# A change to a kernel

A Trainium2 kernel in raw Bass. Each change is traced through the code before it is run; then its result is given, and at the end why.

## The inputs

The reference program's inputs, by name, type and shape:

~~~text
L0_attn_hidden_states: float32 [16, 256, 128]
L0_attn_Wq: float32 [128, 128]
L0_attn_bq: float32 [128]
L0_attn_Wk: float32 [128, 128]
L0_attn_bk: float32 [128]
L0_attn_Wv: float32 [128, 128]
L0_attn_bv: float32 [128]
L0_attn_Wfq: float32 [128, 128]
L0_attn_bfq: float32 [128]
L0_attn_Wfk: float32 [128, 128]
L0_attn_bfk: float32 [128]
L0_ffn_norm_scale: float32 [128]
L0_ffn_gate_w: float32 [32, 128]
L0_ffn_gate_b: float32 [32]
L0_ffn_w1: float32 [32, 256, 128]
L0_ffn_b1: float32 [32, 256]
L0_ffn_w2: float32 [32, 128, 128]
L0_ffn_b2: float32 [32, 128]
~~~

## The kernel

This version passes the check below. Parts that the changes do not touch are left out, as marked.

~~~python
from contextlib import ExitStack
import concourse.bass as bass
from concourse import mybir
P = 128
H = 128
NTOK = 4096
NTILE = NTOK // P
NCHUNK = 2
CT = NTILE // NCHUNK
NE = 32
TOPK = 4
PAIRS = CT * TOPK
GT = 4
EW = 3 * H
ST = -(-(CT * TOPK + NE - 1) // (2 * GT)) * 2 * GT
NG = ST // GT
GW = GT * H
SLOTS = ST * P
# ... lines 19 to 24 left out
NRG = CT // GT
# ... lines 26 to 28 left out
NGF = NCHUNK * NG
# ... lines 30 to 35 left out
STORE_LAG = 6
# ... lines 37 to 39 left out
ACT = mybir.ActivationFunctionType
F32 = mybir.dt.float32
# ... lines 42 to 47 stand in the diff
        body(k, k % 2, k // 2)
    for first, stop, run in ((lead, cut or n, body), (cut or n, n, late)):
# ... lines 50 to 58 left out
def wait_count(eng, sem, count):
    if not isinstance(count, int) or count > 0:
        eng.wait_ge(sem, count)
def build(nc, x, wq, bq, wk, bk, wvT, bv, wfqT, bfq, wfkT, bfk,
          nscale, gwT, gate_b, w12T, b1, b2, out, xs, ys):
    with ExitStack() as ctx:
        def sb(name, shape, dt=F32):
            return ctx.enter_context(nc.sbuf_tensor(name, shape, dt))
# ... lines 67 to 76 stand in the diff
        swish = sb("swish", [P, 2, GW])
        hid = sb("hid", [P, 2, GW])
        hidT = sb("hidT", [P, 2, GW])
        yrow = sb("yrow", [P, 2, GW])
# ... lines 81 to 83 left out
        before = sb("before", [P, P], BF16)
        ones = sb("ones", [P, P], BF16)
# ... lines 86 to 94 left out
        gw = sb("gw", [P, NE])
        gb_f = sb("gb_f", [96, NE])
# ... lines 97 to 103 stand in the diff
        wq_s = sb("wq_s", [P, H])
        wk_s = sb("wk_s", [P, H])
        wfq_s = sb("wfq_s", [P, H])
        wfk_s = sb("wfk_s", [P, H])
# ... lines 108 to 114 stand in the diff
        dif = sb("dif", [P, CT])
        var = sb("var", [P, CT])
        vq = sb("vq", [P, 2 * CT])
        rs = sb("rs", [P, 2 * CT])
        nshift = sb("nshift", [P, CT])
# ... lines 120 to 137 left out
        pos = sb("pos", [P, PAIRS], I32)
        pos_a = sb("pos_a", [P, PAIRS], I32)
        pos_b = sb("pos_b", [P, PAIRS], I32)
        row = sb("row", [P, NCHUNK * PAIRS], I32)
        dlog = sb("dlog", [P, PAIRS])
        elog = sb("elog", [P, PAIRS])
# ... lines 144 to 150 stand in the diff
        ssum = sb("ssum", [P, 2, 4])
        vext = sb("vext", [P, 2, 2, H + 2])
        qT = hidT[:, 1].rearrange("p (s n) -> p s n", s=2)
        kvd = sb("kvd", [P, 2, KVW])
        weightsT = [[glulin[:, 0].rearrange("p s n -> p (s n)"), glulin[:, 1].rearrange("p s n -> p (s n)")],
                    [xT[:].rearrange("p s n -> p (s n)"), hidT[:].rearrange("p s n -> p (s n)")]]
        drec = sb("drec", [P, 2, NHEAD])
# ... lines 158 to 165 stand in the diff
        SPAN = PS[0:NE, 4, 2:3]
        BASE = PS[:, 4, 4:4 + NE]
        EID = PS[0:1, 4, 64:64 + ST]
        EXPERT = PS[:, 7, 384:384 + NE]
        WTOP = [PS[:, 5, 256 + c * PAIRS:256 + (c + 1) * PAIRS] for c in range(NCHUNK)]
        KV = PS[:, 6, 0:H + 2]
        CTX = PS[:, 7, 0:2 * KVW].rearrange("p (a n) -> p a n", a=2)
        x_loaded = [sem(f"x_loaded{g}") for g in range(NRG)]
# ... lines 174 to 189 left out
        u_done = sem("u_done")
        u2_done = sem("u2_done")
# ... lines 192 to 196 left out
        b2_done = sem("b2_done")
        b2_added = sem("b2_added")
        uT_done = sem("uT_done")
# ... lines 200 to 214 left out
        scattered = [sem(f"scattered{c}") for c in range(NCHUNK)]
        xrow_loaded = [sem(f"xrow_loaded{r}") for r in range(2)]
# ... lines 217 to 223 stand in the diff
        swish_ready = sem("swish_ready")
        hid_ready = sem("hid_ready")
        hidT_ready = sem("hidT_ready")
        yrow_ready = sem("yrow_ready")
# ... lines 228 to 250 left out
        attn_done = sem("attn_done")
        based = sem("based")
# ... lines 253 to 259 stand in the diff
        ZW = PAIRS // 2 * H
        NZ = SLOTS * H // (P * ZW)
# ... lines 262 to 264 left out
        def w1_pair(k):
            return W[:, bass.ds(k * (2 * EW), 2 * EW)].rearrange("p (e n) -> p e n", n=EW)[:, :, 0:2 * H]
        block = ctx.enter_context(nc.Block())
        @block.sync
        def _(sp):
# ... lines 270 to 273 left out
            sp.dma_start(scale_col[:], nscale).then_inc(router_loaded, 16)
            sp.dma_start(gw[:], gwT).then_inc(router_loaded, 16)
            sp.dma_start(gb_f[:], gate_b.partition_broadcast(96)).then_inc(router_loaded, 16)
            for r in range(3):
                sp.dma_start(b1_f[NE * r:NE * r + NE, :], b1).then_inc(b_loaded, 16)
            for k in range(TOPK):
                sp.dma_start(b2_s[NE * k:NE * k + NE, :], b2).then_inc(b_loaded, 16)
            sp.wait_ge(zero_ready, 1)
            for c in range(NCHUNK):
# ... lines 283 to 286 left out
                if c == 0:
# ... lines 288 to 290 left out
                    sp.dma_start(W[:], w12T).then_inc(w_loaded, 16)
                    for dst, src in ((wq_s, wq), (wk_s, wk), (wfq_s, wfqT), (wfk_s, wfkT)):
                        sp.dma_start(dst[:], src).then_inc(attn_loaded, 16)
                    sp.dma_start(qkvW[:, 2 * H:3 * H], wvT).then_inc(attn_loaded, 16)
                    sp.dma_start(bqk_s[:, 0:1], bq).then_inc(attn_loaded, 16)
                    sp.dma_start(bqk_s[:, 1:2], bk).then_inc(attn_loaded, 16)
                    for n, src in enumerate((bfq, bfk, bv)):
                        sp.dma_start(abias_f[:, n * H:(n + 1) * H], src.partition_broadcast(96)).then_inc(attn_loaded, 16)
                    sp.wait_ge(bias_ready, 2)
                    for q in range(3):
                        sp.dma_start(b1_3[q:q + 1, :].rearrange("o (e n) -> o e n", n=2 * H),
# ... lines 302 to 310 stand in the diff
                    sp.dma_start(ys_v[c][bass.ds(k, 1)].rearrange("g p n -> (g p) n"), yrow[:, r, :])\
                        .then_inc(yrow_stored[r], 16)
                lead = STORE_LAG + 2
                held = {1: (NG - 5, NG - 4), 2: (NG - 3,), 3: (NG - 2,), 4: (NG - 1,)}
                for c in range(NCHUNK):
                    if c:
                        store(c - 1, NG - STORE_LAG, (NG - STORE_LAG) % 2)
                    sp.wait_ge(scattered[c], 16 * PAIRS * (f + 1))
                    for k in range(lead):
                        load(c, k, k % 2)
                        if k >= STORE_LAG:
                            store(c, k - STORE_LAG, (k - STORE_LAG) % 2)
                        for n in held.get(k, ()) if c else ():
                            store(c - 1, n, n % 2)
                    with sp.Fori(0, (NG - lead) // 2) as i:
# ... lines 326 to 332 left out
            for c in range(NCHUNK):
                for g in range(NCG):
                    sp.wait_ge(b2_added, NCHUNK + c + 1)
                    done = PAIRS * (NCHUNK + c) + CG * TOPK * (g + 1)
                    sp.wait_ge(combined, done - TOPK if done == PAIRS * NPHASE else done)
# ... lines 338 to 341 left out
            sp.wait_ge(combined, PAIRS * NPHASE)
            sp.dma_start(out_v[NTILE // CG - 1][:, CG - 1], X[:, (NTILE - 1) * H:NTILE * H]).then_inc(out_stored, 16)
            sp.wait_ge(out_stored, 16 * (NCHUNK * NCG + 1))
        @block.gpsimd
        def _(pool):
            made = [0]
            def step(ins):
                made[0] += 1
                ins.then_inc(const_step, 1)
# ... lines 351 to 385 left out
            for q in range(NRG):
# ... lines 387 to 391 left out
                with nc.allow_low_precision(reason="sums of at most one 1, then of at most four"):
# ... lines 393 to 396 left out
                    if q < NRG - 1:
                        pool.wait_ge(mask_ready, q + 1)
                        wait_count(pool, tsum_ready, q)
                        g.tensor_tensor(halves[:], m[:, 0:2 * NE], m[:, 2 * NE:4 * NE], ALU.add).then_inc(halves_ready, 1)
                        pool.wait_ge(halves_ready, q + 1)
# ... lines 402 to 416 stand in the diff
                if 20 <= i < 32 and (i - 20) % 3 == 0:
                    pool.wait_ge(mask_ready, NRG + (i - 20) // 3 + 1)
                elif i == 31:
                    pool.wait_ge(counted, NCHUNK)
                elif i == 33:
                    pool.wait_ge(based, 2 * NCHUNK)
                elif i == 35:
# ... lines 424 to 428 left out
                elif i == 58:
                    pool.wait_ge(b2_done, 1)
                elif i == 61:
                    pool.wait_ge(b2_added, 1)
            def keep_to_attention(c, i):
                ph = NCHUNK + c
                k, part = divmod((i - 9 - 2 * c) * 355 // 100, 10)
# ... lines 436 to 439 left out
                elif i == 47 or i == 49:
                    pool.wait_ge(logits_done, ph * NRG + (i - 45) // 2)
                elif 53 <= i < 53 + 2 * NRG and i % 2:
                    pool.wait_ge(mask_ready, ph * NRG + (i - 51) // 2)
                elif i == 61:
                    pool.wait_ge(counted, ph + 1)
            def keep_to_b2(i):
                if i == 16:
                    pool.wait_ge(b2_copied, 4 * NCHUNK)
                elif i == 20 or i == 24:
# ... lines 450 to 461 stand in the diff
                        pool.wait_ge(rows_ready, GT)
                    for k in range(TOPK):
                        if c:
                            keep_to_experts(ph // NCHUNK, 0, t * TOPK + k)
                        elif ph:
                            keep_to_attention(1, t * TOPK + k)
                        else:
# ... lines 469 to 476 stand in the diff
                for r in range(2):
                    pool.wait_ge(yrow_stored[r], 16 * (NG // 2) * (ph + 1))
# ... lines 479 to 481 left out
                for t in range(CT):
                    if ph and t % CG == 0:
                        pool.wait_ge(combined, PAIRS * (ph - 1) + TOPK * (t + CG))
# ... lines 485 to 504 left out
        def _(act):
# ... lines 506 to 509 left out
            def route(ph, n):
# ... lines 511 to 522 stand in the diff
                    act.wait_ge(router_loaded, 16 * NROUTER)
                for q in range(NRG):
                    Q = ph * NRG + q
                    act.wait_ge(uT_done, Q + 1)
                    wait_count(act, logits_done, Q - 1)
# ... lines 528 to 533 stand in the diff
                    if t in SCALAR_TILES:
                        act.wait_ge(u_done, CT // 2 * ph + SCALAR_TILES.index(t) + 1)
                    else:
                        act.wait_ge(u2_done, CT // 2 * ph + VECTOR_TILES.index(t) + 1)
                    a.activation(xt, xt, ACT.Identity, scale=bscale[:, t:t + 1], bias=bshift[:, t:t + 1])\
                        .then_inc(base_done, 1)
# ... lines 540 to 617 stand in the diff
                    for j in range(4):
                        step(i * 4 + (8 + j), j % 2, i * 2 + (8 + j) // 2)
                seam()
                for k in range(NG + 3, NG + 8):
                    step(k, k % 2, k // 2)
                with act.Fori(0, (NGF - NG - 8) // 4) as i:
# ... lines 624 to 626 left out
            def attention(c, n):
# ... lines 628 to 630 left out
                def norm_rows(k, s):
                    wait_count(act, qkv_turned, k + (a0 - 1))
                    for i in range(2):
                        t = k * 2 + i
                        a.activation(arow[:, s, i * H:(i + 1) * H], X[:, bass.ds((t + c * CT) * H, H)], ACT.Identity,
                                     scale=rs[:, bass.ds(t, 1)], bias=nshift[:, bass.ds(t, 1)]).then_inc(arow_ready, 1)
                def step(k, r, m):
                    s = 1 - r
                    if live(k, -1, NB):
                        norm_rows(k + 1, s)
                    if live(k, 0, NB):
                        act.wait_ge(qkv_turned, k + (a0 + 1))
                        a.activation(aT[:, r, :], PS[:, 0, 0:2 * H], ACT.Copy).then_inc(aT_ready, 1)
                    if live(k, 2, NB):
                        act.wait_ge(qkv_turned, k + (a0 + 1))
                        wait_count(act, ctx_kv_done, k + (b0 - 2))
                        a.activation(qT[:, r, :], PS[:, 1, 0:2 * H], ACT.Copy).then_inc(qT_ready, 1)
                    if live(k, 1, NB):
                        act.wait_ge(nmax_ready, k + n0)
                        wait_count(act, ctx_kv_done, k + (b0 - 2))
                        for i in range(4):
                            a.activation(esm[:, s, i, :], PS[:, 2 + 2 * s + i // 2, (i % 2) * H:(i % 2 + 1) * H], ACT.Exp,
                                         bias=nmax[:, s, i:i + 1], accum_out=ssum[:, s, i:i + 1]).then_inc(esm_ready, 1)
                    if c == 0 and live(k, 1, NB):
                        act.wait_ge(srec_ready, k + n0)
                        for i in range(2):
                            a.activation(vext[:, s, i, 0:H], PS[:, 2 + 2 * s + i, 2 * H:3 * H], ACT.Copy,
                                         scale=vext[:, s, i, H:H + 1]).then_inc(v_copied, 1)
# ... lines 659 to 662 left out
            def shifted_w1(k, r, m):
                act.wait_ge(shift_done, k + 1)
                a.activation(w1_pair(k), TP[r].rearrange("p (e n) -> p e n", e=2), ACT.Copy).then_inc(w_ready, 1)
            sweep(act, 0, NE // 2, 0, shifted_w1)
            def add_b2(f):
                for c in range(NCHUNK):
                    act.wait_ge(b2_turned, f * NCHUNK + c + 1)
                    for i in range(2):
# ... lines 671 to 676 stand in the diff
                route(NCHUNK + c, NCHUNK + 2 * c + 1)
# ... lines 678 to 680 left out
        def _(dve):
# ... lines 682 to 687 left out
            def stats(t, c):
                v.bn_stats(st[:, bass.ds(t * 6, 6)], X[:, bass.ds(t * H, H)]).then_inc(stats_done[c], 1)
            def normalise(c, done, n, rows):
# ... lines 691 to 702 left out
                link(v.reciprocal(rs[:], vq[:]))
                v.scalar_tensor_tensor(nshift[:], sum2[:], -0.5, rs[:, rows], ALU.mult, ALU.mult)\
                    .then_inc(norm_ready, 1)
            def route(ph, n, between=None):
                c = ph % NCHUNK
                normalise(c, 1 if ph < NCHUNK else 3, n, slice(CT, 2 * CT))
# ... lines 709 to 719 stand in the diff
                if ph == 0:
# ... lines 721 to 724 left out
                for q in range(NRG):
                    Q = ph * NRG + q
                    tiles = range(q * GT, (q + 1) * GT)
                    dve.wait_ge(logits_done, Q + 1)
# ... lines 729 to 838 left out
            class Combine:
                def __init__(self, t, r, m, c, f):
                    self.t, self.r, self.m, self.c, self.f, self.ph = t, r, m, c, f, f * NCHUNK + c
                def add(self, j):
# ... lines 843 to 847 left out
                    xt = X[:, bass.ds(t * H + self.c * CT * H, H)]
                    v.scalar_tensor_tensor(xt, YG[:, bass.ds(t * TOPK + j, 1), :].rearrange("p o h -> p (o h)"),
                                           wtop[:, bass.ds(t * TOPK + (self.c * PAIRS + j), 1)], xt,
                                           ALU.mult, ALU.add).then_inc(combined, 1)
                def stats(self):
# ... lines 853 to 859 stand in the diff
                    def add(j):
                        if adding:
                            adding.add(j)
                    add(0)
                    if live(k, 1, NGF):
                        dve.wait_ge(multiplied, k + m0)
                        wait_count(dve, swish_ready, k + (g0 - 2))
                        v.tensor_scalar(glu[:, s, :].rearrange("p (q f) -> p q f", q=GT), h1[:, 0],
                                        LIMIT, None, ALU.min).then_inc(glu_ready, 1)
                    add(1)
                    if live(k, 1, NGF):
                        wait_count(dve, hid_ready, k + (g0 - 2))
                        v.tensor_scalar(lin[:, s, :].rearrange("p (q f) -> p q f", q=GT), h1[:, 1],
                                        -LIMIT, LIMIT, ALU.max, ALU.min).then_inc(lin_ready, 1)
                    add(2)
                    if live(k, 1, NGF):
# ... lines 876 to 882 stand in the diff
                    if adding and f == 0:
                        adding.stats()
# ... lines 885 to 895 left out
                for k in range(COMB_A + 2 * CTA, NGF + 1):
                    step(k, k % 2)
# ... lines 898 to 903 stand in the diff
                if ph == NPHASE - 1:
                    pairs[-1:] = [(stop - 2,), (stop - 1,)]
                for tiles in pairs:
                    t0, n = tiles[0], len(tiles)
                    ending = ph == NPHASE - 1 and t0 == CT - 1
                    for t in tiles:
                        dve.wait_ge(gathered[t % 2], 16 * (TOPK * ((ph * CT + t) // 2 + 1) - ending))
                    if t0 > first:
                        dve.wait_ge(combined, PAIRS * ph + TOPK * (t0 - 2))
                    for k in range(TOPK):
                        for t in tiles:
                            if k:
                                dve.wait_ge(combined, PAIRS * ph + TOPK * t0 + n * (k - 1) + t - t0 + 1)
# ... lines 917 to 919 left out
                            part = PS[:, bank, t % GT * H:(t % GT + 1) * H]
                            w = c * PAIRS + t * TOPK + k
                            v.scalar_tensor_tensor(part if k < TOPK - 1 else xt, YG[:, t * TOPK + k, :], wtop[:, w:w + 1],
                                                   part if k else xt, ALU.mult, ALU.add).then_inc(combined, 1)
                    if ph < NCHUNK:
                        for t in (t0, t0 + 1):
                            dve.wait_ge(combined, PAIRS * ph + TOPK * (t0 + 2) - 2 + t % 2 + 1)
# ... lines 927 to 1013 left out
            def add_b2(f):
# ... lines 1015 to 1026 left out
                for c in range(NCHUNK):
# ... lines 1028 to 1030 left out
                    v.tensor_tensor(xc, xc, PS[:, b:b + 4, :].rearrange("p b n -> p (b n)"), ALU.add).then_inc(b2_added, 1)
# ... lines 1032 to 1050 left out
        def _(pe):
            te = nc.tensor
            def turn(dst, src, n):
                for q in range(n):
                    last = te.transpose(dst[:, q * P:(q + 1) * P], src[:, q * H:(q + 1) * H], ident[:])
                return last
            def route(ph):
                c = ph % NCHUNK
                def turned(q):
# ... lines 1060 to 1067 stand in the diff
                    for i in range(GT):
                        te.matmul(LOG[q % 2][:, i * NE:(i + 1) * NE], tT[:, q % 2, i * P:(i + 1) * P], gw[:],
# ... lines 1070 to 1072 left out
                    te.matmul(LOG[q % 2].rearrange("p (t e) -> p t e", e=NE), parts_on[:],
                              gb_p[:].rearrange("p (o e) -> p o e", o=1).broadcast_to([96, GT, NE]), start=False, stop=True)\
                        .then_inc(logits_done, 1)
                def rank(q):
                    pe.wait_ge(mask_ready, ph * NRG + q + 1)
# ... lines 1078 to 1081 left out
                    if q == NRG - 1:
                        for i in range(GT):
                            last = te.matmul(CNT, own[i], ones[:, 0:1], start=False, stop=(i == GT - 1))
                        last.then_inc(counted, 1)
# ... lines 1086 to 1091 left out
                    if q < NRG - 1:
                        pe.wait_ge(tsum_ready, ph * (NRG - 1) + q + 1)
# ... lines 1094 to 1113 left out
                te.matmul(EID, ones[0:NE, 0:1], ended[:], start=True, stop=True).then_inc(eid_done, 1)
            def experts(f):
                g0 = f * NGF
                def experts_of(g):
                    _, es = nc.values_load_multi_w_load_instructions(
# ... lines 1119 to 1132 stand in the diff
                    wait_count(pe, glu_ready, n + (g0 - 1))
                    wait_count(pe, lin_ready, n + (g0 - 1))
                    for q in range(GT):
                        h1 = H1[r][:, q * 2 * H:(q + 1) * 2 * H]
# ... lines 1137 to 1196 stand in the diff
                def step(k, r, m):
                    s = 1 - r
                    if live(k, 1, NB):
                        pe.wait_ge(aT_ready, k + n0)
                        wait_count(pe, v_copied, (k + (n0 - 2)) * 2)
                        for i in range(2):
                            o = PS[:, 2 + 2 * s + i, 0:3 * H]
                            te.matmul(o, parts_on[:], abias_p[:], start=True, stop=False)
                            te.matmul(o, aT[:, s, i * P:(i + 1) * P], qkvW[:], start=False, stop=True)
                    if live(k, 0, NB):
                        pe.wait_ge(arow_ready, (k + (n0 + 1)) * 2)
                        wait_count(pe, aT_ready, k + n0)
                        last = turn(PS[:, 0, :], arow[:, r, :], 2)
                        if not live(k, 2, NB):
                            last.then_inc(qkv_turned, 1)
                    if live(k, 2, NB):
                        pe.wait_ge(esm_ready, (k + (n0 - 1)) * 4)
                        wait_count(pe, qT_ready, k + (n0 - 2))
                        for i in range(2):
                            last = te.transpose(PS[:, 1, i * P:(i + 1) * P], esm[:, r, 2 * i, :], ident[:])
                        last.then_inc(qkv_turned, 1)
                    if live(k, 3, NB):
                        pe.wait_ge(kvd_ready, (k + (n0 - 2)) * 2)
                        pe.wait_ge(qT_ready, k + (n0 - 2))
                        wait_count(pe, attn_done, k + (n0 - 3))
                        for i in range(2):
                            last = te.matmul(CTX[:, i, :], qT[:, s, i * P:(i + 1) * P], kvd[:, s, :],
                                             start=True, stop=True)
                        if not live(k, 2, NB):
                            last.then_inc(ctx_kv_done, 1)
                    if live(k, 2, NB):
                        pe.wait_ge(v_copied, (k + (n0 - 1)) * 2)
                        wait_count(pe, kvd_ready, (k + (n0 - 2)) * 2)
                        for i in range(2):
                            last = te.matmul(KV, esm[:, r, 2 * i + 1, :], vext[:, r, i, :], start=(i == 0), stop=(i == 1))
                        last.then_inc(ctx_kv_done, 1)
# ... lines 1233 to 1242 left out
            for n, wf in enumerate((wfq_s, wfk_s)):
                last = te.matmul(PS[0:96, 7, n * H:(n + 1) * H], bqk_s[:, n:n + 1].broadcast_to([P, 96]), wf[:],
                                 start=True, stop=True)
            last.then_inc(fold_done, 1)
            def add_b2(f):
                for c in range(NCHUNK):
# ... lines 1249 to 1251 left out
                    for b in range(NRG):
                        last = turn(PS[:, b, :], place[:, b * GW:(b + 1) * GW], GT)
                    last.then_inc(b2_turned, 1)
                for c in range(NCHUNK):
                    for i in range(2):
                        pe.wait_ge(b2_copied, 2 * (f * NCHUNK + c) + i + 1)
                        for t in range(CT // 2):
                            last = te.matmul(PS[:, (0 if c else 4) + 2 * i + t // GT, t % GT * H:(t % GT + 1) * H],
                                             weightsT[c][i][:, t * P:(t + 1) * P], b2_s[:], start=True, stop=True)
                    last.then_inc(b2_done, 1)
# ... lines 1262 to 1277 left out
            for f in range(2):
                pe.wait_ge(route_done, (f + 1) * NCHUNK)
                pe.wait_ge(rows_ready, CT * (f + 1) * NCHUNK)
# ... lines 1281 to 1287 stand in the diff
                    pe.wait_ge(bias_ready, 3)
                    for c in range(NCHUNK):
# ... lines 1290 to 1294 left out
def kernel(L0_attn_hidden_states, L0_attn_Wq, L0_attn_bq, L0_attn_Wk, L0_attn_bk, L0_attn_Wv, L0_attn_bv,
# ... lines 1296 to 1306 left out
    laid = [
# ... lines 1308 to 1312 left out
        ("w12T", np.concatenate([w1.transpose(3, 0, 2, 1).reshape(H, NE, 2 * H), arr["w2"].transpose(2, 0, 1)],
                                axis=2).reshape(H, NE * EW)),
# ... lines 1315 to 1323 left out
    xs = [nc.dram_tensor(f"xs{c}", (SLOTS, H), F32, kind="Internal").ap() for c in range(NCHUNK)]
# ... lines 1325 to 1328 left out
~~~

## The check

Each version is built for the chip and then run in the instruction-level simulator with its race detector on. The run must end, and the outputs must be finite and agree with the reference within bounds. A version can fail by a data race, a semaphore race, a deadlock, NaN or inf, wrong values, a read of memory that it has not written, or a refusal by the build. The simulator fills memory that was never written with NaN and refuses most reads of bytes that still belong to an earlier tile.

## Change 1, to the kernel above

~~~diff
--- before.py
+++ after.py
@@ -42,6 +42,7 @@
 BF16 = mybir.dt.bfloat16
 I32 = mybir.dt.int32
 U32 = mybir.dt.uint32
+U16 = mybir.dt.uint16
 X_AXIS = mybir.AxisListType.X
 def sweep(eng, lead, n, tail, body, cut=None, late=None, steps=2):
     for k in range(lead):
@@ -67,10 +68,11 @@
         def sem(name):
             return ctx.enter_context(nc.semaphore(name))
         X = sb("X", [P, NTILE * H])
-        U = sb("U", [P, NTILE * H])
+        U = sb("U", [P, CT * H])
+        planes = sb("planes", [P, NTILE * 2 * H], U16)
         W = sb("W", [P, NE * EW])
         YG = sb("YG", [P, PAIRS, H])
-        xrow = sb("xrow", [P, 2, GW])
+        xP = sb("xP", [P, 2, 2 * GW], U16)
         xT = sb("xT", [P, 2, GW])
         glulin = sb("glulin", [P, 2, 2, GW])
         glu, lin = glulin[:, 0], glulin[:, 1]
@@ -97,7 +99,7 @@
         gb_r = sb("gb_r", [96, NE])
         gb_p = sb("gb_p", [96, NE], BF16)
         b1_f = sb("b1_f", [96, 2 * H])
-        b1_r = sb("b1_r", [96, 2 * H])
+        b1_r = swish[0:96, 0, 0:2 * H]
         b1_p = sb("b1_p", [96, 2 * H], BF16)
         b1_3 = sb("b1_3", [3, NE * 2 * H], BF16)
         b2_s = sb("b2_s", [P, H])
@@ -108,7 +110,7 @@
         bqk_s = sb("bqk_s", [P, 2])
         qkvW = sb("qkvW", [P, 3 * H])
         abias_f = sb("abias_f", [96, 3 * H])
-        abias_r = sb("abias_r", [96, 3 * H])
+        abias_r = swish[0:96, 1, 0:3 * H]
         abias_p = sb("abias_p", [96, 3 * H], BF16)
         st = sb("st", [P, NTILE * 6])
         sum2 = sb("sum2", [P, CT])
@@ -144,7 +146,7 @@
         esum = sb("esum", [P, CT])
         erec = sb("erec", [P, CT])
         wtop = sb("wtop", [P, NCHUNK * PAIRS])
-        arow = sb("arow", [P, 2, 2 * H])
+        arow = glu
         aT = hidT[:, 0].rearrange("p (s n) -> p s n", s=2)
         nmax = sb("nmax", [P, 2, 4])
         esm = swish[:].rearrange("p s (a h) -> p s a h", a=4)
@@ -158,8 +160,8 @@
         PS = ctx.enter_context(nc.psum_tensor("PS", [P, 8, 512], F32))
         TP = [PS[:, 0, :], PS[:, 1, :]]
         H1 = [PS[:, 2:4, :].rearrange("p a n -> p (a n)"), PS[:, 4:6, :].rearrange("p a n -> p (a n)")]
-        HT = PS[:, 6, :]
-        YP = PS[:, 7, :]
+        HT = [PS[:, 0, :], PS[:, 6, :]]
+        YP = [PS[:, 7, :], PS[:, 1, :]]
         LOG = [PS[:, 2, 0:GT * NE], PS[:, 5, 0:GT * NE]]
         RANK = PS[:, 3, :]
         CNT = PS[0:NE, 4, 0:1]
@@ -217,7 +219,8 @@
         turned = sem("turned")
         xT_ready = sem("xT_ready")
         multiplied = sem("multiplied")
-        seam_turned = sem("seam_turned")
+        lifted = sem("lifted")
+        planes_ready = sem("planes_ready")
         seam_multiplied = sem("seam_multiplied")
         glu_ready = sem("glu_ready")
         lin_ready = sem("lin_ready")
@@ -253,7 +256,7 @@
         out_stored = sem("out_stored")
         x_v = x.rearrange("(c t p) h -> c p t h", c=NCHUNK, p=P)
         out_v = out.rearrange("(g t p) h -> g p t h", t=CG, p=P)
-        xs_v = [a.rearrange("(g p q) h -> g p (q h)", p=P, q=GT) for a in xs]
+        xs_v = [a.bitcast(U16).rearrange("(g r) n -> g r n", r=GW) for a in xs]
         ys_v = [a.rearrange("(g p q) h -> g p (q h)", p=P, q=GT) for a in ys]
         ZN = 8 * H
         zero = YG[:, 0:8, :].rearrange("p (o a) h -> p o (a h)", o=1)
@@ -302,9 +305,9 @@
                                      b1_p[NE * q:NE * q + NE, :]).then_inc(b1_spread, 16)
             def experts(f):
                 def load(c, k, r):
-                    t0 = f * (NGF + 3) + c * NG
-                    wait_count(sp, turned, k + (t0 - 4 if c == 0 and isinstance(k, int) and k < 2 else t0 - 1))
-                    sp.dma_start(xrow[:, r, :], xs_v[c][bass.ds(k, 1)].rearrange("g p n -> (g p) n"))\
+                    wait_count(sp, xT_ready, k + (f * NGF + c * NG - 1))
+                    sp.dma_start_transpose(xP[:, r, :].rearrange("p (w n) -> p w n", w=2),
+                                           xs_v[c][bass.ds(k, 1)].rearrange("g r n -> (g r) n"))\
                         .then_inc(xrow_loaded[r], 16)
                 def store(c, k, r):
                     sp.wait_ge(yrow_ready, k + (f * NGF + c * NG + 1))
@@ -402,15 +405,17 @@
                         g.tensor_tensor(tsum[:, q * NE:(q + 1) * NE], halves[:, 0:NE], halves[:, NE:2 * NE], ALU.add)\
                             .then_inc(tsum_ready, 1)
             def keep_to_experts(f, c, i):
-                k, part = divmod((36 * i + (2750 if c else -100)) // 10, 10)
+                k, part = divmod((36 * i + (2380 if c else -100)) // 10, 10)
                 if k < 1:
                     return
                 if part >= 7 and k < NGF:
                     pool.wait_ge(xT_ready, f * NGF + k + 1)
                 elif part >= 5 and k >= 3:
                     pool.wait_ge(hidT_ready, f * NGF + k - 2)
+                elif part >= 2 and k >= 3:
+                    pool.wait_ge(turned, f * NGF + k - 2)
                 elif part >= 2:
-                    pool.wait_ge(turned, f * (NGF + 3) + k + 1)
+                    pool.wait_ge(xT_ready, f * NGF + k)
                 elif k > 1:
                     pool.wait_ge(multiplied, f * (NGF + 4) + k - 1)
             def keep_to_front(i):
@@ -450,12 +455,12 @@
                     pool.wait_ge(b2_done, NCHUNK + (i - 16) // 4)
             def scatter(ph):
                 c = ph % NCHUNK
-                pool.wait_ge(u_done, CT // 2 * (ph + 1))
-                pool.wait_ge(u2_done, CT // 2 * (ph + 1))
                 pool.wait_ge(rows_ready, CT * ph + (GT if ph else 1))
                 if ph < NCHUNK:
                     pool.wait_ge(filled[c], 16 * NZ)
                 for t in range(CT):
+                    if t % GT == 0:
+                        pool.wait_ge(planes_ready, NRG * ph + t // GT + 1)
                     if t and t % GT == 0:
                         pool.wait_ge(rows_ready, CT * ph + t + GT)
                     elif ph == 0 and t == 1:
@@ -469,8 +474,8 @@
                             keep_to_front(t * TOPK + k)
                         i = c * PAIRS + t * TOPK + k
                         pool.indirect_dma_start(
-                            out=xs[c], out_offset=bass.IndirectOffsetOnAxis(ap=row[:, i:i + 1], axis=0),
-                            in_=U[:, (c * CT + t) * H:(c * CT + t + 1) * H], in_offset=None,
+                            out=xs[c].bitcast(U16), out_offset=bass.IndirectOffsetOnAxis(ap=row[:, i:i + 1], axis=0),
+                            in_=planes[:, (c * CT + t) * 2 * H:(c * CT + t + 1) * 2 * H], in_offset=None,
                         ).then_inc(scattered[c], 16)
             def gather(ph):
                 c = ph % NCHUNK
@@ -511,12 +516,12 @@
                 c = ph % NCHUNK
                 normalise(n)
                 act.wait_ge(norm_ready, n + 1)
-                if ph >= NCHUNK:
-                    act.wait_ge(scattered[c], 16 * PAIRS * (ph // NCHUNK))
+                wait_count(act, uT_done, NRG * ph)
+                wait_count(act, planes_ready, NRG * ph)
                 def rows(first, stop):
                     for t in SCALAR_TILES[first:stop]:
                         i = (c * CT + t) * H
-                        a.activation(U[:, i:i + H], X[:, i:i + H], ACT.Identity, scale=rs[:, CT + t:CT + t + 1],
+                        a.activation(U[:, t * H:(t + 1) * H], X[:, i:i + H], ACT.Identity, scale=rs[:, CT + t:CT + t + 1],
                                      bias=nshift[:, t:t + 1]).then_inc(u_done, 1)
                 rows(0, GT)
                 if ph == 0:
@@ -528,6 +533,18 @@
                     a.activation(tT[:, q % 2, :], TP[q % 2], ACT.Copy, scale=scale_col[:, 0:1]).then_inc(tT_done, 1)
                     if q == 0:
                         rows(GT, CT // 2)
+                if ph >= NCHUNK:
+                    act.wait_ge(scattered[c], 16 * PAIRS * (ph // NCHUNK))
+                for q in range(NRG):
+                    Q, i = ph * NRG + q, (c * CT + q * GT) * 2 * H
+                    act.wait_ge(u_done, CT // 2 * ph + (q + 1) * (GT // 2))
+                    act.wait_ge(u2_done, CT // 2 * ph + (q + 1) * (GT // 2))
+                    wait_count(act, planes_ready, Q - 1)
+                    a.activation(hid[:, q % 2, :], U[:, q * GW:(q + 1) * GW], ACT.Copy, bias=1.0).then_inc(lifted, 1)
+                    act.wait_ge(lifted, Q + 1)
+                    a.activation(planes[:, i:i + 2 * GW].rearrange("p (t w h) -> p t w h", w=2, h=H),
+                                 hid[:, q % 2, :].bitcast(U16).rearrange("p (t h w) -> p t w h", w=2, h=H), ACT.Copy)\
+                        .then_inc(planes_ready, 1)
                 act.wait_ge(res_ready, ph + 1)
                 for t in range(CT):
                     xt = X[:, (c * CT + t) * H:(c * CT + t + 1) * H]
@@ -540,78 +557,72 @@
                 act.wait_ge(dlog_ready, ph + 1)
                 a.activation(elog[:], dlog[:], ACT.Exp).then_inc(elog_ready, 1)
             def experts(f):
-                g0, t0, m0 = f * NGF, f * (NGF + 3), f * (NGF + 4)
-                def copy_y(n, r, m, bank):
+                g0, m0 = f * NGF, f * (NGF + 4)
+                def copy_y(n, r, m):
                     wait_count(act, yrow_stored[r], (m + (g0 // 2)) * 16)
-                    a.activation(yrow[:, r, :], bank, ACT.Copy).then_inc(yrow_ready, 1)
+                    a.activation(yrow[:, r, :], YP[r], ACT.Copy).then_inc(yrow_ready, 1)
                 def swish_of(n, r):
                     act.wait_ge(glu_ready, n + (g0 + 1))
                     wait_count(act, hid_ready, n + (g0 - 1))
                     a.activation(swish[:, r, :], glu[:, r, :], ACT.Gelu_apprx_sigmoid).then_inc(swish_ready, 1)
                 def copy_hid(n, r):
-                    a.activation(hidT[:, r, :], HT, ACT.Copy).then_inc(hidT_ready, 1)
-                def copy_rows(n, r):
-                    act.wait_ge(turned, n + (t0 + 1))
+                    act.wait_ge(turned, n + (g0 + 1))
+                    a.activation(hidT[:, r, :], HT[r], ACT.Copy).then_inc(hidT_ready, 1)
+                def join_rows(n, r, m):
+                    act.wait_ge(xrow_loaded[r], (m + (g0 // 2 + 1)) * 16)
                     wait_count(act, multiplied, n + (m0 - 1))
-                    a.activation(xT[:, r, :], TP[r], ACT.Copy, bias=1.0).then_inc(xT_ready, 1)
+                    a.activation(xT[:, r, :].bitcast(U16).rearrange("p (q n w) -> p q n w", q=GT, w=2),
+                                 xP[:, r, :].rearrange("p (w n q) -> p q n w", q=GT, w=2), ACT.Copy).then_inc(xT_ready, 1)
                 def step(k, r, m):
                     s = 1 - r
                     if live(k, 5, NGF) and not (isinstance(k, int) and NG + 3 <= k <= NG + 4):
                         act.wait_ge(multiplied, k + (m0 - 1))
-                        copy_y(k - 5, s, m - (3 if r == 0 else 2), YP)
+                        copy_y(k - 5, s, m - (3 if r == 0 else 2))
                     if live(k, 2, NGF):
                         swish_of(k - 2, r)
                     if live(k, 3, NGF):
-                        act.wait_ge(turned, k + (t0 + 1))
                         wait_count(act, multiplied, k + (m0 - 1))
                         copy_hid(k - 3, s)
-                    copy_rows(k, r)
+                    join_rows(k, r, m)
                 def seam():
                     k, m = NG, NG // 2
-                    z, y = 3 * f, 4 * f
+                    y = 4 * f
                     act.wait_ge(multiplied, k + (m0 - 1))
-                    copy_y(k - 5, 1, m - 3, YP)
+                    copy_y(k - 5, 1, m - 3)
                     swish_of(k - 2, 0)
-                    act.wait_ge(seam_turned, z + 1)
-                    act.wait_ge(multiplied, k + (m0 - 1))
                     copy_hid(k - 3, 1)
                     act.wait_ge(seam_multiplied, y + 1)
-                    copy_y(k - 4, 0, m - 2, YP)
+                    copy_y(k - 4, 0, m - 2)
                     swish_of(k - 1, 1)
+                    copy_hid(k - 2, 0)
                     act.wait_ge(seam_multiplied, y + 2)
-                    copy_y(k - 3, 1, m - 2, YP)
-                    act.wait_ge(seam_turned, z + 2)
-                    copy_hid(k - 2, 0)
-                    copy_rows(k, 0)
-                    copy_rows(k + 1, 1)
+                    copy_y(k - 3, 1, m - 2)
+                    copy_hid(k - 1, 1)
                     act.wait_ge(seam_multiplied, y + 3)
-                    copy_y(k - 2, 0, m - 1, YP)
-                    act.wait_ge(seam_turned, z + 3)
-                    copy_hid(k - 1, 1)
+                    copy_y(k - 2, 0, m - 1)
                     act.wait_ge(seam_multiplied, y + 4)
-                    copy_y(k - 1, 1, m - 1, YP)
+                    copy_y(k - 1, 1, m - 1)
+                    join_rows(k, 0, m)
+                    join_rows(k + 1, 1, m)
                     swish_of(k, 0)
-                    copy_rows(k + 2, 0)
+                    join_rows(k + 2, 0, m + 1)
                 def end():
                     n, m = NGF, NGF // 2
                     act.wait_ge(multiplied, n + (m0 - 1))
-                    copy_y(n - 5, 1, m - 3, YP)
+                    copy_y(n - 5, 1, m - 3)
                     swish_of(n - 2, 0)
-                    act.wait_ge(turned, n + (t0 + 1))
                     copy_hid(n - 3, 1)
                     swish_of(n - 1, 1)
                     act.wait_ge(multiplied, n + (m0 + 1))
-                    copy_y(n - 4, 0, m - 2, YP)
-                    act.wait_ge(turned, n + (t0 + 2))
+                    copy_y(n - 4, 0, m - 2)
                     copy_hid(n - 2, 0)
                     act.wait_ge(multiplied, n + (m0 + 2))
-                    copy_y(n - 3, 1, m - 2, TP[1])
-                    act.wait_ge(turned, n + (t0 + 3))
+                    copy_y(n - 3, 1, m - 2)
                     copy_hid(n - 1, 1)
                     act.wait_ge(multiplied, n + (m0 + 3))
-                    copy_y(n - 2, 0, m - 1, YP)
+                    copy_y(n - 2, 0, m - 1)
                     act.wait_ge(multiplied, n + (m0 + 4))
-                    copy_y(n - 1, 1, m - 1, H1[0][:, 0:GW])
+                    copy_y(n - 1, 1, m - 1)
                 for k in range(8):
                     step(k, k % 2, k // 2)
                 with act.Fori(0, (NG - 8) // 4) as i:
@@ -671,6 +682,7 @@
                         a.activation(weightsT[c][i], PS[:, 2 * i:2 * i + 2, :].rearrange("p b n -> p (b n)"), ACT.Copy)\
                             .then_inc(b2_copied, 1)
             add_b2(0)
+            act.wait_ge(b2_done, NCHUNK)
             experts(0)
             for c in range(NCHUNK):
                 attention(c, NCHUNK + 2 * c)
@@ -709,11 +721,11 @@
                 link(v.tensor_scalar(bscale[:], rs[:, 0:CT], 0.5, 1.0, ALU.mult, ALU.add))
                 v.scalar_tensor_tensor(bshift[:], sum2[:], -0.25, rs[:, 0:CT], ALU.mult, ALU.mult).then_inc(res_ready, 1)
                 dve.wait_ge(norm_ready, n + 1)
-                if ph >= NCHUNK:
-                    dve.wait_ge(scattered[c], 16 * PAIRS * (ph // NCHUNK))
+                wait_count(dve, uT_done, NRG * ph)
+                wait_count(dve, planes_ready, NRG * ph)
                 for t in VECTOR_TILES:
                     i = (c * CT + t) * H
-                    v.tensor_scalar(U[:, i:i + H], X[:, i:i + H], rs[:, CT + t:CT + t + 1], nshift[:, t:t + 1],
+                    v.tensor_scalar(U[:, t * H:(t + 1) * H], X[:, i:i + H], rs[:, CT + t:CT + t + 1], nshift[:, t:t + 1],
                                     ALU.mult, ALU.add).then_inc(u2_done, 1)
                 if between:
                     between()
@@ -853,7 +865,7 @@
                     dve.wait_ge(combined, self.t * TOPK + (PAIRS * self.ph + TOPK))
                     stats(self.t + self.c * CT, self.c)
             def experts(f):
-                g0, t0, m0 = f * NGF, f * (NGF + 3), f * (NGF + 4)
+                g0, m0 = f * NGF, f * (NGF + 4)
                 def step(k, r, adding=None):
                     s = 1 - r
                     h1 = H1[s].rearrange("p (q g f) -> p g q f", q=GT, g=2)
@@ -876,7 +888,7 @@
                         dve.wait_ge(swish_ready, k + g0)
                         dve.wait_ge(lin_ready, k + g0)
                         if live(k, 3, NGF):
-                            dve.wait_ge(turned, k + (t0 + 1))
+                            dve.wait_ge(turned, k + (g0 - 2))
                         v.scalar_tensor_tensor(hid[:, s, :], lin[:, s, :], 1.0, swish[:, s, :], ALU.add, ALU.mult)\
                             .then_inc(hid_ready, 1)
                     add(3)
@@ -898,6 +910,8 @@
             def combine(ph, first, stop):
                 c = ph % NCHUNK
                 bank = 6 if c else 0
+                if c == 0:
+                    dve.wait_ge(hidT_ready, (ph // NCHUNK + 1) * NGF - 1)
                 if ph != NCHUNK:
                     dve.wait_ge(b2_added, ph // NCHUNK * NCHUNK + NCHUNK)
                 pairs = [(t0, t0 + 1) for t0 in range(first, stop, 2)]
@@ -1060,8 +1074,7 @@
                     pe.wait_ge(u_done, CT // 2 * ph + (q + 1) * (GT // 2))
                     pe.wait_ge(u2_done, CT // 2 * ph + (q + 1) * (GT // 2))
                     wait_count(pe, tT_done, ph * NRG + q - 1)
-                    t0 = (c * CT + q * GT) * H
-                    turn(TP[q % 2], U[:, t0:t0 + GW], GT).then_inc(uT_done, 1)
+                    turn(TP[q % 2], U[:, q * GW:(q + 1) * GW], GT).then_inc(uT_done, 1)
                 def scores(q):
                     pe.wait_ge(tT_done, ph * NRG + q + 1)
                     wait_count(pe, topi_done, (ph * NRG + q - 1) * GT)
@@ -1119,14 +1132,10 @@
                         eid[0:1, bass.ds(g * GT, GT)], engines=[te.engine], min_val=0, max_val=(NE - 1) * EW,
                         skip_runtime_bounds_check_because="the router cuts them to NE - 1 times EW")
                     return es
-                def turn_rows(n, r, m):
-                    pe.wait_ge(xrow_loaded[r], (m + (g0 // 2 + 1)) * 16)
-                    wait_count(pe, xT_ready, n + (g0 - 1))
-                    return turn(TP[r], xrow[:, r, :], GT)
                 def turn_hid(n, r):
                     pe.wait_ge(hid_ready, n + (g0 + 1))
-                    wait_count(pe, hidT_ready, n + g0)
-                    return turn(HT, hid[:, r, :], GT)
+                    wait_count(pe, hidT_ready, n + (g0 - 1))
+                    turn(HT[r], hid[:, r, :], GT).then_inc(turned, 1)
                 def first_product(n, r):
                     es = experts_of(n)
                     pe.wait_ge(xT_ready, n + (g0 + 1))
@@ -1137,60 +1146,55 @@
                         last = te.matmul(h1, xT[:, r, q * P:(q + 1) * P], W[:, bass.ds(es[q], 2 * H)],
                                          start=True, stop=True)
                     return last
-                def second_product(n, r, bank, copied):
+                def second_product(n, r):
                     es = experts_of(n)
                     pe.wait_ge(hidT_ready, n + (g0 + 1))
-                    wait_count(pe, yrow_ready, copied + g0)
+                    wait_count(pe, yrow_ready, n + (g0 - 1))
                     for q in range(GT):
-                        last = te.matmul(bank[:, q * H:(q + 1) * H], hidT[:, r, q * P:(q + 1) * P],
+                        last = te.matmul(YP[r][:, q * H:(q + 1) * H], hidT[:, r, q * P:(q + 1) * P],
                                          W[:, bass.ds(es[q] + 2 * H, H)], start=True, stop=True)
                     return last
-                def step(k, r, m):
-                    last = turn_rows(k, r, m)
+                def step(k, r):
                     if live(k, 3, NGF):
-                        last = turn_hid(k - 3, 1 - r)
-                    last.then_inc(turned, 1)
+                        turn_hid(k - 3, 1 - r)
                     if live(k, 1, NGF):
                         last = first_product(k - 1, 1 - r)
                         if live(k, 4, NGF) and not (isinstance(k, int) and k == NG + 3):
-                            last = second_product(k - 4, r, YP, k - 4)
+                            last = second_product(k - 4, r)
                         last.then_inc(multiplied, 1)
                 def seam():
                     k = NG
-                    turn_hid(k - 3, 1).then_inc(seam_turned, 1)
+                    turn_hid(k - 3, 1)
                     first_product(k - 1, 1).then_inc(multiplied, 1)
-                    second_product(k - 4, 0, YP, k - 4).then_inc(seam_multiplied, 1)
-                    turn_rows(k, 0, k // 2).then_inc(turned, 1)
-                    second_product(k - 3, 1, YP, k - 3).then_inc(seam_multiplied, 1)
-                    turn_hid(k - 2, 0).then_inc(seam_turned, 1)
-                    turn_rows(k + 1, 1, k // 2).then_inc(turned, 1)
-                    second_product(k - 2, 0, YP, k - 2).then_inc(seam_multiplied, 1)
-                    turn_hid(k - 1, 1).then_inc(seam_turned, 1)
+                    second_product(k - 4, 0).then_inc(seam_multiplied, 1)
+                    turn_hid(k - 2, 0)
+                    second_product(k - 3, 1).then_inc(seam_multiplied, 1)
+                    turn_hid(k - 1, 1)
+                    second_product(k - 2, 0).then_inc(seam_multiplied, 1)
+                    second_product(k - 1, 1).then_inc(seam_multiplied, 1)
                     first_product(k, 0).then_inc(multiplied, 1)
-                    second_product(k - 1, 1, YP, k - 1).then_inc(seam_multiplied, 1)
-                    turn_rows(k + 2, 0, k // 2 + 1).then_inc(turned, 1)
                     first_product(k + 1, 1).then_inc(multiplied, 1)
                 def end():
                     n = NGF
-                    turn_hid(n - 3, 1).then_inc(turned, 1)
+                    turn_hid(n - 3, 1)
                     first_product(n - 1, 1).then_inc(multiplied, 1)
-                    second_product(n - 4, 0, YP, n - 4).then_inc(multiplied, 1)
-                    turn_hid(n - 2, 0).then_inc(turned, 1)
-                    second_product(n - 3, 1, TP[1], n - 4).then_inc(multiplied, 1)
-                    turn_hid(n - 1, 1).then_inc(turned, 1)
-                    second_product(n - 2, 0, YP, n - 3).then_inc(multiplied, 1)
-                    second_product(n - 1, 1, H1[0][:, 0:GW], n - 3).then_inc(multiplied, 1)
+                    second_product(n - 4, 0).then_inc(multiplied, 1)
+                    turn_hid(n - 2, 0)
+                    second_product(n - 3, 1).then_inc(multiplied, 1)
+                    turn_hid(n - 1, 1)
+                    second_product(n - 2, 0).then_inc(multiplied, 1)
+                    second_product(n - 1, 1).then_inc(multiplied, 1)
                 for k in range(8):
-                    step(k, k % 2, k // 2)
+                    step(k, k % 2)
                 with pe.Fori(0, (NG - 8) // 8) as i:
                     for j in range(8):
-                        step(i * 8 + (8 + j), j % 2, i * 4 + (8 + j) // 2)
+                        step(i * 8 + (8 + j), j % 2)
                 seam()
                 for k in range(NG + 3, NG + 8):
-                    step(k, k % 2, k // 2)
+                    step(k, k % 2)
                 with pe.Fori(0, (NGF - NG - 8) // 8) as i:
                     for j in range(8):
-                        step(i * 8 + (NG + 8 + j), j % 2, i * 4 + (NG + 8 + j) // 2)
+                        step(i * 8 + (NG + 8 + j), j % 2)
                 end()
             def attention(c):
                 n0 = c * NB
@@ -1281,7 +1285,7 @@
                 if f == 0:
                     pe.wait_ge(b2_added, NCHUNK)
                 for i in range(NIDLE_E[f]):
-                    te.matmul(YP, ones[:], ones[:, 0:1].broadcast_to([P, GW]), start=True, stop=True)
+                    te.matmul(YP[0], ones[:], ones[:, 0:1].broadcast_to([P, GW]), start=True, stop=True)
                 experts(f)
                 pe.wait_ge(yrow_ready, (f + 1) * NGF)
                 if f == 0:
~~~

### Trace

1. Hunks in order.
 - U16 name added. U shrinks to CT*H; planes (u16) and xP replace half of U and xrow.
 - b1_r and abias_r become parts of swish, and arow becomes glu.
 - HT becomes banks 0 and 6, YP banks 7 and 1.
 - seam_turned goes; lifted and planes_ready arrive. xs_v becomes a u16 view of 512 rows by 256.
 - SP load waits on xT_ready and transposes into xP.
 - Pool pacing changes; the scatter reads planes after planes_ready.
 - ACT route writes U per chunk, then hid, then planes. ACT experts use join_rows, and the seam is re-ordered.
 - ACT gains a b2_done wait. DVE waits change in route, step and combine.
 - PE turns from the short U, turns hid into HT[r], and loses turn_rows; its seam is re-ordered.

2. Constants: CT=16, PAIRS=64, ST=96, NG=24, NGF=48, GW=512. Space per partition: U loses 8 KiB, planes adds 16 KiB, xP equals xrow at 4 KiB, and b1_r, abias_r and arow free 1, 1.5 and 2 KiB. Growth is 3.5 KiB, small.

3. Does the data layout hold? A planes row is w then h, 256 u16. The transpose of 512 rows by 256 gives xP[p, w, r]. join_rows reads "p (w n q)", so r = 4n+q, and writes xT position q*128+n with halves w interleaved. The old view "(g p q) h" also put row 4p+q in tile q, and ys_v still does. The +1.0 formerly in copy_rows is now in the lift to hid. ScalarE computes in fp32, so 16-bit integers pass exactly. A transpose of 2-byte elements issued from SP into SBUF fits the Trainium skill's DMA page (2-byte dtype, HWDGE, partition multiple of 16). The layout is consistent.

4. Do the two HT and YP banks get reused safely? `turn_hid(n, r)` waits hidT_ready ≥ n+g0-1, so the copy of n-2 is done. `second_product` waits yrow_ready ≥ n+g0-1, so YP[r] of n-2 has been copied. For n=2, f=0 both waits are for 1. This closes.

5. Is hidT[r] overwritten early? ACT step k waits multiplied ≥ k-1+m0 and copies n=k-3. PE step k-1 ended with second_product(k-5), which is n-2. At k=8 the wait is 7 and the product of group 3 is done, before hidT of group 5 overwrites that slot. Closed.

6. Is hid[s] safe on DVE? Step k writes group k-1 after turned ≥ k+g0-2, so group k-3 is turned. Closed. combine with c == 0 waits hidT_ready ≥ (f+1)*48-1, which covers HT[0]'s last even group, 46.

7. Now the seam at k=24, f=0, ACT side with m=12. Its order is copy_y(19), swish(22), copy_hid(21), copy_y(20), swish(23), copy_hid(22), copy_y(21), copy_hid(23), copy_y(22), copy_y(23), and only then `join_rows(k, 0, m)`. Formerly `copy_rows(k, 0)` and `copy_rows(k + 1, 1)` came before copy_y of groups 22 and 23. The last copy is `copy_y(k - 1, 1, m - 1)`, which waits yrow_stored[1] ≥ (11+0)*16 = 176. Slot 1 stores are groups 1, 3, ..., so the eleventh is group 21.

8. When does SP issue store(0, 21)? For c=1 SP does store(0, 18), waits scattered[1], then loops k. `held = {1: (NG - 5, NG - 4), 2: (NG - 3,), ...}` is unchanged: after load(1, 1) come stores 19 and 20, and after load(1, 2) comes store 21. The Fori body is left out, but held starts at group 19 and the line before at 18, so groups 2 to 17 belong to the earlier loop. Pool's `16 * (NG // 2) * (ph + 1)` confirms twelve stores per slot and chunk.

9. What does each load wait for? `wait_count(sp, xT_ready, k + (f * NGF + c * NG - 1))`.
 - load(1, 0): 23, met by joins 0 to 22.
 - load(1, 1): 24, met by join 23, made in ACT step 23 before the seam.
 - Stores 19 and 20 then wait yrow_ready 20 and 21, met by seam copies 19 and 20.
 - load(1, 2): 25, which needs the join of group 24, the first join_rows of the seam.

10. Can anything release that? join_rows(24) stands behind copy_y(23) on ACT's in-order stream. copy_y(23) wants 176 on yrow_stored[1]. At that point slot 1 has stores 1, 3, ..., 19, ten of them, value 160. Store 21 stands behind SP's wait for xT_ready 25, while xT_ready is 24. No other engine increments either semaphore in the printed lines: stores increment yrow_stored, join_rows increments xT_ready. The cycle is closed.

11. Does the same point work for slot 0? copy_y(22, 0, 11) wants 176 on yrow_stored[0], groups 0 to 20. Store 20 follows load(1, 1) and is reachable, so ACT gets past it and stops exactly at copy_y(23).

12. Remaining places. Lifted data: the lift is waited for before the split, hid slots are guarded by planes_ready ≥ Q-1, and scatter waits planes_ready per quarter. The removed seam_turned waits are replaced by turned inside copy_hid. The added b2_done wait covers xT and hidT as weightsT for f=0. glu as arow: ACT reads glu in swish_of before writing arow, with `copy_hid`'s wait for `turned`, which follows that read through DVE's hid and PE's turn, in between, and PE's turns precede the next experts products. Readers of b1_r and abias_r in swish are in left-out lines.

13. Forecast: the first half of the run should proceed through chunk 0, then ACT is expected to wait for store 21 while SP waits for join 24. This holds on every schedule, since both are waits in program order. No certain earlier fault was found, so a hang is forecast at the seam of experts(0).

Verdict before the run: it deadlocks (chance of passing: 4 in 100).

### Result

The version deadlocked.

~~~text
DeadlockException: Deadlock detected!
simulate(): machine quiescent with 6 timeline(s) still parked — deadlock:
  Core 0: ACT waits for SP, SP waits for ACT.
  The program has branches, so an instruction said to be still to come may never run.
  Core 0: ACT is stuck at I-2873 (Activation, kernel.py:563): yrow_stored1 (Sem164) is 160 and must be >= 176. SP I-167 (DMACopy, kernel.py:314) would add 16, but comes 1 instruction after I-165, where SP is stuck; 16 more instructions would add to it.
  Core 0: SP is stuck at I-165 (DmaTransposeAnt, kernel.py:309): xT_ready (Sem152) is 24 and must be >= 25. ACT I-2876 (Activation, kernel.py:574) would add 1, but comes 2 instructions after I-2873, where ACT is stuck; 35 more instructions would add to it.
  Core 0: PL is stuck at I-988 (EventSemaphore, just before kernel.py:499): yrow_stored0 (Sem163) is 176 and must be >= 192. SP I-171 (DMACopy, kernel.py:314) would add 16, but comes 3 instructions after I-165, where SP is stuck; 15 more instructions would add to it.
  Core 0: DVE is stuck at I-4352 (RegisterAlu, just before kernel.py:879): multiplied (Sem153) is 24 and must be >= 25. PE I-7717 (Matmult, kernel.py:1146) would add 1, but comes 8 instructions after I-7697, where PE is stuck; 55 more instructions would add to it.
  Core 0: PE is stuck at I-7697 (EventSemaphore, just before kernel.py:1146): xT_ready (Sem152) is 24 and must be >= 25. ACT I-2876 (Activation, kernel.py:574) would add 1, but comes 2 instructions after I-2873, where ACT is stuck; 35 more instructions would add to it.
~~~

## Trying a fix

Steps 9 and 10 found it: ACT I-2873 is `copy_y(k - 1, 1, m - 1)` at 160 of 176, SP I-165 is `load(1, 2)` at 24 of 25. A repair must put join 24 ahead of that copy; the seam is what changed, `held` is not.

~~~diff
--- before.py
+++ after.py
@@ -601,8 +601,8 @@
                     act.wait_ge(seam_multiplied, y + 3)
                     copy_y(k - 2, 0, m - 1)
+                    join_rows(k, 0, m)
+                    join_rows(k + 1, 1, m)
                     act.wait_ge(seam_multiplied, y + 4)
                     copy_y(k - 1, 1, m - 1)
-                    join_rows(k, 0, m)
-                    join_rows(k + 1, 1, m)
                     swish_of(k, 0)
                     join_rows(k + 2, 0, m + 1)
~~~

Joins 24 and 25 need only loads 0 and 1 of chunk 1 and `multiplied` 23 and 24, all reachable. Join 24 releases load 2, store 21 follows, and `copy_y` of group 23 gets its 176. Join 26 still finds load 2. Semaphore totals and space stay the same. The remaining risk is a race or wrong value behind the seam, in the attention, the second layer's routing or left-out lines, which the hang hid. Chance of passing: 79 in 100.

The patched version passed the check.

The run confirms that joins 24 and 25 ahead of the copy of group 23 end the hang; it was not run on a chip. The patch cures the fault and keeps the change. The two joins were moved together, so the run does not show whether moving join 24 alone would do, and the last copy now also stands behind chunk 1's first two loads. "A repair must put join 24 ahead of that copy" is false: `held` could instead issue store 21 before `load(1, 2)`. "the seam is what changed" omits that the load's wait changed too, from `turned` to `xT_ready`.

## Why change 1 failed

The deciding rule comes from the code and the message: each queue holds its later instructions behind an unmet wait, so two queues that each wait for work behind the other's wait never move. Before the change the load waited for PE's `turned`, and ACT's `copy_rows(k, 0)` and `copy_rows(k + 1, 1)` stood ahead of the last two copies. The same waits would hang a chip too. The Trainium skill's page on debugging hangs names unsatisfiable semaphore waits as a cause.

The trace in hindsight. The forecast was right, and steps 7 to 10 decided it; their counts hold when recounted.

Step 8 took the earlier stores partly from the left-out loop; the reported count of slot 1 settles that. Step 11 is confirmed by Pool's line, where `yrow_stored0` stands at 176. Step 12 leaned on left-out lines for the readers of `b1_r` and `abias_r`. The patched version keeps those lines and passed the check.

To carry over. When a load's wait moves to a later event on another engine, or that engine's instructions are re-ordered, list both queues in order across the changed part and check that every store a copy waits for is issued before any load that waits on work behind that copy.
